# Decoder block: causal self-attention, cross-attention and feed-forward with layer norms

A Trainium2 kernel in raw Bass, and a series of changes to it. Each change is traced through the code, then its result is given.

The kernel runs one transformer decoder block on 2 x 1024 tokens of 256 channels, with causal self-attention, cross-attention to 77 context positions and a feed-forward layer. Queries and keys are split into three bf16 parts by ACT, DVE and Pool, sent through DRAM by SP and stacked in `stacks`, so that PE can form scores from 96 part rows plus three shift rows. Each `Attention` object builds one list, `pe`, of chunks, shifts, row products, norms, scores and products; PE, ACT, DVE, Pool and SP all walk that same list. Eight head groups per attention share PSUM banks and `probs` slots, and `heads_out` is divided by softmax sums that travel through DRAM as reciprocals. Counting semaphores such as `max_full`, `max_read`, `split_v`, `split_p` and `bias_added` order the engines.

## The inputs

The reference program's inputs, by name, type and shape:

~~~text
x: float32 [2, 1024, 256]
ctx_1024: float32 [2, 77, 256]
L0_xattn_Wq_s: float32 [16, 256, 16]
L0_xattn_bq_s: float32 [16, 16]
L0_xattn_Wk_s: float32 [16, 256, 16]
L0_xattn_bk_s: float32 [16, 16]
L0_xattn_Wv_s: float32 [16, 256, 16]
L0_xattn_bv_s: float32 [16, 16]
L0_xattn_W1: float32 [256, 256]
L0_xattn_b1: float32 [256]
L0_xattn_g1: float32 [256]
L0_xattn_be1: float32 [256]
L0_xattn_Wq_c: float32 [16, 256, 16]
L0_xattn_bq_c: float32 [16, 16]
L0_xattn_Wk_c: float32 [16, 256, 16]
L0_xattn_bk_c: float32 [16, 16]
L0_xattn_Wv_c: float32 [16, 256, 16]
L0_xattn_bv_c: float32 [16, 16]
L0_xattn_W2: float32 [256, 256]
L0_xattn_b2: float32 [256]
L0_xattn_g2: float32 [256]
L0_xattn_be2: float32 [256]
L0_xattn_g3: float32 [256]
L0_xattn_be3: float32 [256]
L0_xattn_Wf1: float32 [256, 1024]
L0_xattn_bf1: float32 [1024]
L0_xattn_Wf2: float32 [1024, 256]
L0_xattn_bf2: float32 [256]
~~~

## The kernel

This version passes the check below. Parts that the changes do not touch are left out, as marked.

~~~python
from contextlib import ExitStack
import concourse.bass as bass
from concourse import mybir
ALU = mybir.AluOpType
ACT = mybir.ActivationFunctionType
AX = mybir.AxisListType
F32 = mybir.dt.float32
F32R = mybir.dt.float32r
BF16 = mybir.dt.bfloat16
P = 128
B, T, C, H, D = 2, 1024, 256, 16, 16
S_CTX = 77
FF = 4 * C
EPS = 1e-5
HI, LO = 0, 1
PASSES = [(HI, HI), (HI, LO), (LO, HI)]
KC = C // P
CHUNK = 512
CT = CHUNK // P
NCH = B * T // CHUNK
TILES = T // P
GH = 4
NG = B * H // GH
GW = GH * D
PARTS = 3
QP = [0, 0, 0, 1, 1, 2]
KP = [0, 1, 2, 0, 1, 0]
ROWS = D * len(QP)
ROWS_S = ROWS + PARTS
SCALE = float(D) ** 0.5
NEG = -1e30
BANK = 512
M_BANKS = 3
S_BANKS = 3
P_SLOTS = 3
BQ_S, BK_S, BQ_C, BK_C, G1, BE1, G2, BE2, G3, BE3, BF1 = 0, 2, 4, 6, 8, 10, 12, 14, 16, 18, 20
NCOLS = 20 + FF // P
BV_S, B1, BV_C, B2, BF2 = range(5)
W1, WQ_C, W2 = 0, C, 2 * C
class Attention:
    def __init__(self, causal, keys, buffers, lead, gap, rows):
# ... lines 42 to 57 left out
            keys_t = (t + 1) * P if causal else keys
            for s in range(0, keys_t, BANK):
                w = min(BANK, keys_t - s)
                nh = min(BANK // w, GH)
                self.chunks += [(t, h, nh, s, w) for h in range(0, GH, nh)]
        if causal:
            ends = [max(u for u, (ui, _, _) in enumerate(self.units) if ui == step) for step in (2, 3, 3, 3, 5)]
            self.moves = dict(zip(("loaded", "inverted", "stored", "spread", "divided"), ((1, u) for u in ends)))
        else:
            self.moves = {"loaded": (2, 4), "inverted": (3, 0), "stored": (3, 1), "spread": (3, 3), "divided": (3, 6)}
        self.order(lead, gap, rows)
    def order(self, lead, gap, rows):
        def spread(costs):
            total, at, out = sum(costs), 0.0, []
            for c in costs:
                out.append(at / total)
                at += c
            return out
        unit_at = spread([self.unit_width(u) + BANK for u in range(len(self.units))])
        chunk_at = spread([nh * w + 64 for _, _, nh, _, w in self.chunks])
        stream = [(g + chunk_at[c], ("chunk", g, c)) for g in range(NG) for c in range(len(self.chunks))]
        stream += [(g + 1 + gap, ("shift", g)) for g in range(NG)]
        for n, (first, second, normed) in enumerate(rows):
            stream += [(first + lead, ("rows", n, 0)), (second + lead, ("rows", n, 1)), (normed + lead, ("norm", n))]
        stream.sort(key=lambda e: e[0])
        self.pe, self.uses = [], []
        def use(what):
            if what[0] == "norm":
                self.pe.append(what)
                return
            self.pe.append(("m", len(self.uses)))
            self.uses.append(what)
        for g in range(NG):
            for u, (ui, h, k) in enumerate(self.units):
                while stream and stream[0][0] <= g + unit_at[u] + lead:
                    use(stream.pop(0)[1])
                self.pe.append(("score", g, u))
                if u + 1 == len(self.units) or self.units[u + 1][0] != ui:
                    if ui:
                        self.pe.append(("product", g, ui - 1))
                    elif g:
                        self.pe.append(("product", g - 1, self.n_steps - 1))
        for _, what in stream:
            use(what)
        self.pe.append(("product", NG - 1, self.n_steps - 1))
        self.use_at = {what: i for i, what in enumerate(self.uses)}
# ... lines 104 to 106 left out
    def unit_index(self, g, ui):
        return g * len(self.units) + sum(u[0] < ui for u in self.units)
    def behind(self, what, g, u):
        lag, unit = self.moves[what]
        return g - lag if g >= lag and u == unit else None
    def left(self, what):
        return range(NG - self.moves[what][0], NG)
    def step_end(self, g, u):
        ui = self.units[u][0]
        return ui if u + 1 == len(self.units) or self.units[u + 1][0] != ui else None
    def masks(self, g, ui):
        return self.kt * g + sum(len(pieces) for pieces, _ in self.steps[:ui + 1])
    def probs_slot(self, g, ui):
        return (self.n_steps * g + ui + (not self.causal)) % P_SLOTS
SELF = Attention(True, T, buffers=3, lead=1.35, gap=0.12, rows=[(6.8, 6.9, 7.15), (7.3, 7.4, 7.6)])
CROSS = Attention(False, S_CTX, buffers=5, lead=2.3, gap=0.5, rows=[(7.05, 7.15, 7.55), (7.6, 7.7, 7.99)])
SELF_EARLY = [14, 18, 22, 26, 30, 36, 44]
CROSS_EARLY = [12, 16]
def at_least(eng, sem, value):
    if not isinstance(value, int) or value > 0:
        eng.wait_ge(sem, value)
def build(nc, x, w_qkv, w_ctx, w_mid, w_f1, w_f2, ctx_t, cols, rows, out):
    x_d = x.rearrange("b t c -> (b t) c").rearrange("(n p) c -> p n c", p=P)
    out_d = out.rearrange("b t c -> (b t) c").rearrange("(n p) c -> p n c", p=P)
    q_dram = nc.dram_tensor("q_parts", (PARTS, NG, GW, T), BF16).ap()
    k_dram = nc.dram_tensor("k_parts", (PARTS, NG, GW, T), BF16).ap()
    qc_dram = nc.dram_tensor("qc_parts", (PARTS, NG, GW, T), BF16).ap()
    heads_dram = nc.dram_tensor("heads", (2, NG, GH, 2 * D, T), F32).ap()
    recip_dram = nc.dram_tensor("recip_rows", (2, NG // 2, 2 * GH, T), F32).ap()
    kc_dram = nc.dram_tensor("kc_parts", (PARTS, NG, GW, S_CTX), BF16).ap()
    with ExitStack() as ctx:
        def sb(name, shape, dt=F32):
            return ctx.enter_context(nc.sbuf_tensor(name, shape, dt))
        def sem(name):
            return ctx.enter_context(nc.semaphore(name))
# ... lines 142 to 157 left out
        with ExitStack() as self_only:
            arena_v = self_only.enter_context(nc.sbuf_tensor("arena_v", [P, NG * TILES * GW], F32))
# ... lines 160 to 181 left out
        with ExitStack() as attention_only:
            stacks = attention_only.enter_context(nc.sbuf_tensor("stacks", [ROWS_S, 6, GH, T], BF16))
            arena_p = attention_only.enter_context(nc.sbuf_tensor("arena_p", [P, P_SLOTS * GH * T], F32))
        q_stack = stacks[:, 0:5, :, :]
        k_self = stacks[:, 3:6, :, :]
        k_ctx = stacks[:, 5, :, :].rearrange("p h t -> p (h t)")[:, 0:NG * GH * S_CTX]\
            .rearrange("p (g h t) -> p g h t", g=NG, h=GH)
        probs = arena_p[:, :].rearrange("p (s h t) -> p s h t", s=P_SLOTS, h=GH)
        wf2r = sb("wf2r", [P, 2, FF // P, C], F32R)
        hid_r = sb("hid_r", [P, 2, FF // P, CHUNK], F32R)
        xn_r = sb("xn_r", [P, 2, 2, KC, CHUNK], F32R)
        sb("scratch_place", [P, 4 * 1024])
        wqkv_r = sb("wqkv_r", [P, 2, KC, 3 * C], F32R)
        at = [4 * 1024]
        def scratch(*shape):
            n = 1
            for s in shape:
                n *= s
            a = arena_p[:, at[0]:at[0] + n]
# ... lines 201 to 209 left out
        ps = ctx.enter_context(nc.psum_tensor("ps", [P, 8, 512], F32))
# ... lines 211 to 221 left out
        tp_full, tp_read = sem("tp_full"), sem("tp_read")
        ring_full = sem("ring_full")
        acc_full, acc_read = sem("acc_full"), sem("acc_read")
        split_a, split_v, split_p = sem("split_a"), sem("split_v"), sem("split_p")
        parts_out = [sem(f"parts_out{s}") for s in range(4)]
        wf1_halves, wf2_halves = sem("wf1_halves"), sem("wf2_halves")
        wqkv_halves, xn_low_a = sem("wqkv_halves"), sem("xn_low_a")
        xn_full, xn_low = sem("xn_full"), sem("xn_low")
        hid_full, hid_done, hid_low = sem("hid_full"), sem("hid_done"), sem("hid_low")
        out_done = sem("out_done")
        class Sems:
            def __init__(self, pre, a):
                s = lambda name: sem(f"{pre}_{name}")
# ... lines 235 to 257 left out
        U_KC, U_QC, U_H = 4 * NCH, 4 * NCH + 2, 4 * NCH + 2 + 2 * NCH
        def split_unit(u):
            if u < U_KC:
                n, s = divmod(u, 4)
                dst, c0 = (q_dram, BQ_S) if s < 2 else (k_dram, BK_S)
                hh = s % 2
            elif u < U_QC:
                hh = u - U_KC
                d = [kc_dram[:, 4 * b + 2 * hh:4 * b + 2 * hh + 2, :, :] for b in range(B)]
                return B * S_CTX, BK_C + hh, [(a.rearrange("p g r t -> (g r) p t"), b * S_CTX, S_CTX)
                                              for b, a in enumerate(d)]
            else:
                n, hh = divmod(u - U_QC, 2)
                dst, c0 = qc_dram, BQ_C
            b, t0 = n // 2, (n % 2) * CHUNK
            a = dst[:, 4 * b + 2 * hh:4 * b + 2 * hh + 2, :, t0:t0 + CHUNK]
            return CHUNK, c0 + hh, [(a.rearrange("p g r t -> (g r) p t"), 0, CHUNK)]
        def parts_landed(u):
            return 16 * sum(2 if U_KC <= v < U_QC else 1 for v in range(u % 4, u + 1, 4))
        def unit_bank(u):
            if u < U_KC:
                return (2, 6, 7, 2)[u % 4]
            return (2, 6)[u % 2] if u < U_H else 2 + u % 4
        block = ctx.enter_context(nc.Block())
        @block.sync
        def _(sp):
# ... lines 284 to 294 left out
            def store_parts(u):
                width, _, dsts = split_unit(u)
                sp.wait_ge(split_p, u + 1)
                for dst, c0, w in dsts:
                    sp.dma_start(dst, parts[:, u % 4, :, c0:c0 + w]).then_inc(parts_out[u % 4], 16)
            def load_blocks(src, dst, which, gs, arrived):
                for blk in range(len(QP)):
                    sp.dma_start(dst[blk * D:(blk + 1) * D],
# ... lines 303 to 310 left out
            def attention(a, s, lo, hi=None):
                def load_shift(g):
                    sp.wait_ge(s.max_read, a.use_at["shift", g] + 1)
                    for k in range(PARTS):
                        n = GH * TILES
                        dst = q_stack[ROWS + k:ROWS + k + 1, g % a.nb, :, :]
                        sp.dma_start(dst.rearrange("o h (i t) -> o (h i) t", t=P), shift_t[k * n:(k + 1) * n, :])\
                            .then_inc(s.shift_in[g % a.nb], 16)
                def load_heads(g):
                    if g % 2 == 0:
                        return
                    sp.wait_ge(s.heads_stored, 16 * (g + 1))
                    at_least(sp, s.heads_done, g // 2)
                    src = heads_dram[0 if a.causal else 1, g - 1:g + 1].rearrange("g h r t -> (g h) r t")
                    sp.dma_start(sums[:, :], src[:, D, :].rearrange("h (s c) -> h s c", c=sums.shape[1]))\
                        .then_inc(s.heads_in, 16)
                    sp.dma_start(heads_out[:, g // 2, :], src[:, 0:D, :]).then_inc(s.heads_in, 16)
                def store_recips(g):
                    if g % 2 == 0:
                        return
                    sp.wait_ge(s.recips_done, g // 2 + 1)
                    dst = recip_dram[0 if a.causal else 1, g // 2]
                    sp.dma_start(dst.rearrange("h (s c) -> (h s) c", c=sums.shape[1]), sums[:, :])\
                        .then_inc(s.recips_stored, 16)
                def spread_recips(g):
                    if g % 2 == 0:
                        return
                    dst = recip_dram[0 if a.causal else 1, g // 2]
                    sp.wait_ge(s.recips_stored, 16 * (g // 2 + 1))
                    at_least(sp, s.heads_done, g // 2)
                    sp.dma_start(recips[:, :], dst.rearrange("h (o t) -> h o t", o=1).to_broadcast([2 * GH, D, T]))\
                        .then_inc(s.recips_in, 16)
                for op, *what in a.pe[lo:hi]:
                    if op == "m" and a.uses[what[0]][0] == "shift":
                        load_shift(a.uses[what[0]][1])
                    if op == "score" and a.behind("loaded", *what) is not None:
                        load_heads(a.behind("loaded", *what))
                    if op == "score" and a.behind("stored", *what) is not None:
                        store_recips(a.behind("stored", *what))
                    if op == "score" and a.behind("spread", *what) is not None:
                        spread_recips(a.behind("spread", *what))
                    if a.causal and op == "score" and what[0] == NG - 1 and a.step_end(*what) == 1:
                        sp.wait_ge(S1.v_set, NG)
                        sp.dma_start(wf1, w_f1.rearrange("(k p) n -> p k n", p=P)).then_inc(ff_in, 16)
                        sp.dma_start(wf2, w_f2.rearrange("(k p) n -> p k n", p=P)).then_inc(ff_in, 16)
                    if op == "score" and what[1] + 1 == len(a.units):
                        if what[0] + a.nb < NG:
                            load_stacks(a, s, what[0] + a.nb)
                        if a.causal and what[0] == NG - 3:
                            sp.wait_ge(S1.scores, len(a.units) * (NG - 2))
                            load_blocks(kc_dram, k_ctx.rearrange("p g h t -> p (g h) t"), KP, slice(0, NG), S2.k_in)
                if hi is None:
                    for g in range(NG):
                        if g in a.left("loaded"):
                            load_heads(g)
                        if g in a.left("stored"):
                            store_recips(g)
                        if g in a.left("spread"):
                            spread_recips(g)
            def wait_parts(units):
                for slot in range(4):
                    sp.wait_ge(parts_out[slot], parts_landed(max(u for u in range(units) if u % 4 == slot)))
            for u in range(U_QC):
                if u == 2 * NCH:
# ... lines 375 to 379 left out
            load_stacks(SELF, S1, 2)
            wait_parts(U_QC)
            attention(SELF, S1, 0)
            for n in range(NCH):
# ... lines 384 to 387 left out
                if n == 1:
                    wait_parts(U_QC + NCH)
                if n >= 1 and n < NCH - 1:
                    load_stacks(CROSS, S2, 2 * n - 2)
# ... lines 392 to 402 left out
        def _(pool):
            c = [0]
            def made(ins, n=1):
                ins.then_inc(consts, 1)
                c[0] += 1
            made(pool.memset(identf[:, :], 0.0))
            made(pool.memset(identb[:, :], 0.0))
            made(pool.memset(maskb[:, :], 0.0))
            made(pool.memset(neghalf[:, :], -0.5))
            pool.wait_ge(consts, 4)
            for m in (identf, identb):
                made(pool.affine_select(out=m[:, :], in_=m[:, :], compare_op=ALU.not_equal, fill=1.0, base=0,
                                        pattern=[[-1, P]], channel_multiplier=1))
            made(pool.affine_select(out=maskb[:, :], in_=maskb[:, :], compare_op=ALU.is_ge, fill=NEG, base=0,
                                    pattern=[[-1, P]], channel_multiplier=1))
            def ln_root(k):
                pool.wait_ge(ln_var, k + 1)
                pool.tensor_scalar(veps[:, k % 2, :], mean_var[:, k % 2, :, 1], EPS, None, ALU.add)\
                    .then_inc(ln_veps, 1)
                pool.wait_ge(ln_veps, k + 1)
                pool.tensor_tensor(rstd[:, k % 2, :], veps[:, k % 2, :], neghalf[:, :], ALU.pow)\
                    .then_inc(ln_rstd, 1)
            def add_bias(k):
                n = k % NCH
                r = (B1, B2, BF2)[k // NCH]
                pool.wait_ge(ln_done, CT * (k + 1))
                if k == 0:
                    pool.wait_ge(row_in, 16)
                for j in range(CT):
                    xt = xs[:, n * CT + j, :]
                    ins = pool.tensor_tensor(xt, xt, row[:, r, :], ALU.add)
                ins.then_inc(bias_added, 1)
            def third_parts(*units):
                for u in units:
                    width, _, _ = split_unit(u)
                    p = parts[:, u % 4, :, 0:width]
                    pool.wait_ge(split_v, 2 * u + 2)
                    pool.tensor_tensor(p[:, 2, :], rest[:, u % 2, 0:width], p[:, 1, :], ALU.subtract)\
                        .then_inc(split_p, 1)
            def weight_halves(high, low, w, done):
                pool.tensor_copy(high, w).then_inc(done, 1)
                pool.wait_ge(done, 1)
                pool.tensor_tensor(low, w, high, ALU.subtract).then_inc(done, 1)
            def attention(a, s, lo=0, hi=None):
                def set_v(g):
                    pool.wait_ge(acc_read, 2 * a_at["v", 1 + 2 * (g // (NG // B))] + 2 if a.causal
                                 else 2 * a_at["vc", 0] + 2)
                    if a.causal:
                        at_least(pool, s.pv, a.n_steps * (g - 2))
                        src = v_self[:, g, :, :].rearrange("p i (h d) -> p i h d", d=D)
                        dst = v_group[:, g % 3, :, :, 0:D]
                    else:
                        src = v_ctx[:, :, :].rearrange("p g (h d) -> p g h d", d=D)
                        dst = v_group[0:S_CTX, 0, :, :, 0:D]
                    pool.tensor_copy(dst, src).then_inc(s.v_set, 1)
                def split_shift(g):
                    pool.wait_ge(s.maxima, g + 1)
                    m = max_a[:, g % 2, :, :].rearrange("p h i -> p (h i)")
                    base = 5 * g
                    pool.tensor_scalar(neg_m[:, :], m, -1.0, None, ALU.mult).then_inc(s.shift_step, 1)
                    pool.wait_ge(s.shift_step, base + 1)
                    pool.tensor_copy(shift[:, 0, :], neg_m[:, :]).then_inc(s.shift_step, 1)
                    pool.wait_ge(s.shift_step, base + 2)
                    pool.tensor_tensor(neg_r[:, :], neg_m[:, :], shift[:, 0, :], ALU.subtract)\
                        .then_inc(s.shift_step, 1)
                    pool.wait_ge(s.shift_step, base + 3)
                    pool.tensor_copy(shift[:, 1, :], neg_r[:, :]).then_inc(s.shift_step, 1)
                    pool.wait_ge(s.shift_step, base + 4)
                    pool.tensor_tensor(shift[:, 2, :], neg_r[:, :], shift[:, 1, :], ALU.subtract)\
                        .then_inc(s.shift_step, 1)
                def mask(g, ui):
                    pool.wait_ge(s.exps, a.unit_index(g, ui + 1))
                    for i, q0, w, off in a.steps[ui][0]:
                        blk = probs[:, a.probs_slot(g, ui), :, off:off + P]
                        pool.affine_select(out=blk, in_=blk, compare_op=ALU.is_ge, fill=0.0, base=0,
                                           pattern=[[0, GH], [1, P]], channel_multiplier=-1).then_inc(s.masked, 1)
                if lo == 0:
                    set_v(0)
                for op, *what in a.pe[lo:hi]:
                    if op == "m" and a.uses[what[0]] == ("chunk", a.uses[what[0]][1], len(a.chunks) - 1):
                        g = a.uses[what[0]][1]
                        split_shift(g)
                        if not a.causal and g in (NG - 5, NG - 4):
                            add_bias(NCH + 2 + g - (NG - 5))
                        if not a.causal and g == NG - 1:
                            pool.wait_ge(ff_in, 32)
                            weight_halves(*wf1r, wf1, wf1_halves)
                    if op == "norm":
                        ln_root((NCH if a.causal else 2 * NCH) + what[0])
                    if op == "score" and a.causal and a.step_end(*what) is not None:
                        mask(what[0], a.step_end(*what))
                        if a.step_end(*what) == 0 and what[0] + 1 < NG:
                            set_v(what[0] + 1)
            made(pool.memset(v_group[:, :, :, :, D:32], 1.0))
            def low_half(k):
                for kc in range(KC):
                    pool.wait_ge(tp_read, 2 * k + kc + 1)
                    pool.tensor_tensor(xn_r[:, LO, k % 2, kc, :], xn_t[:, k % 2, kc, :], xn_r[:, HI, k % 2, kc, :],
                                       ALU.subtract).then_inc(xn_low_a, 1)
            ln_root(0)
            ln_root(1)
            low_half(0)
            ln_root(2)
            low_half(1)
            add_bias(0)
            third_parts(*range(0, 4))
            low_half(2)
            ln_root(3)
            add_bias(1)
            third_parts(*range(4, 8))
            low_half(3)
            add_bias(2)
            third_parts(*range(8, 12))
            add_bias(3)
            pool.wait_ge(bias_added, NCH)
            made(pool.memset(k_self[ROWS:ROWS_S, :, :, :], 1.0))
            pool.wait_ge(consts, 9)
            third_parts(*range(12, U_QC))
            attention(SELF, S1)
            add_bias(NCH)
            add_bias(NCH + 1)
            third_parts(*range(U_QC, U_QC + 4))
            ln_root(NCH + 2)
            ln_root(NCH + 3)
# ... lines 527 to 529 left out
            attention(CROSS, S2, CROSS_EARLY[1])
            pool.wait_ge(S2.pv, CROSS.n_steps * NG)
            weight_halves(wf2r[:, HI], wf2r[:, LO], wf2, wf2_halves)
            add_bias(2 * NCH)
# ... lines 534 to 538 left out
        def _(act):
            def copy_norm(k):
                i, p = k, k % 2
                gcol, bcol = ((G1, BE1), (G2, BE2), (G3, BE3))[k // NCH]
                for kc in range(KC):
                    act.wait_ge(tp_full, 2 * i + kc + 1)
                    if kc == 0 and 2 <= k < NCH:
                        act.wait_ge(acc_full, 2 * a_at["v", k - 2] + 2)
                    if kc == 0 and NCH + 2 <= k < 2 * NCH:
                        act.wait_ge(ring_full, U_QC + 2 * (k - NCH - 2) + 2)
                    if kc == 0 and 2 * NCH + 2 <= k:
                        act.wait_ge(ring_full, U_H + 8 * (k - 2 * NCH - 2) + 8)
                        act.wait_ge(xn_low, KC * (k - 2 * NCH - 1))
                    if kc == 0 and 2 <= k < NCH:
                        act.wait_ge(xn_low_a, KC * (k - 1))
                    if k >= 2 * NCH or k < NCH:
                        nc.scalar.activation(xn_r[:, HI, p, kc, :], ps[:, kc, :], ACT.Identity,
                                             scale=col[:, gcol + kc:gcol + kc + 1],
                                             bias=col[:, bcol + kc:bcol + kc + 1]).then_inc(xn_full, 1)
                    nc.scalar.activation(xn_t[:, p, kc, :], ps[:, kc, :], ACT.Identity,
                                         scale=col[:, gcol + kc:gcol + kc + 1],
                                         bias=col[:, bcol + kc:bcol + kc + 1]).then_inc(tp_read, 1)
            def split(u):
                width, c, _ = split_unit(u)
                src = ps[:, unit_bank(u), 0:width]
                act.wait_ge(ring_full, u + 1)
                at_least(act, split_v, 2 * (u - 2) + 1)
                nc.scalar.activation(full[:, u % 2, 0:width], src, ACT.Identity, bias=col[:, c:c + 1])\
                    .then_inc(split_a, 1)
                if u >= 4:
                    act.wait_ge(parts_out[u % 4], parts_landed(u - 4))
                nc.scalar.activation(parts[:, u % 4, 0, 0:width], src, ACT.Identity, bias=col[:, c:c + 1])\
                    .then_inc(split_a, 1)
            def attention(a, s):
                def exp(g, u):
                    ui, h, k = a.units[u]
                    unit, width = len(a.units) * g + u, a.unit_width(u)
                    if u == 0 or a.units[u - 1][0] != ui:
                        at_least(act, s.pv, a.n_steps * g + ui - P_SLOTS + 1)
                    act.wait_ge(s.scores, unit + 1)
                    nc.scalar.activation(probs[0:a.kp, a.probs_slot(g, ui), h, k * BANK:k * BANK + width],
                                         ps[0:a.kp, unit % S_BANKS, 0:width], ACT.Exp, scale=SCALE)\
                        .then_inc(s.exps, 1)
                def copy_out(g):
                    act.wait_ge(s.pv, a.n_steps * (g + 1))
                    at_least(act, s.heads_stored, 16 * g)
                    nc.scalar.activation(out_t[:, :], out_region, ACT.Copy).then_inc(s.out_copied, 1)
                def store_out(g):
                    act.wait_ge(s.out_copied, g + 1)
                    act.dma_start(heads_dram[0 if a.causal else 1, g].rearrange("h r t -> (h r) t"), out_t[:, :])\
                        .then_inc(s.heads_stored, 16)
                copied = None
                for op, *what in a.pe:
                    if op == "score":
                        exp(*what)
                        if copied is not None:
                            store_out(copied)
                            copied = None
                    if op == "score" and a.step_end(*what) == 0 and what[0]:
                        copied = what[0] - 1
                        copy_out(copied)
                if copied is not None:
                    store_out(copied)
                if not a.causal:
                    copy_norm(2 * NCH)
                copy_out(NG - 1)
                store_out(NG - 1)
            act.wait_ge(wqkv_in, 16)
            nc.scalar.activation(wqkv_r[:, HI], wqkv, ACT.Copy).then_inc(wqkv_halves, 1)
            act.wait_ge(col_in, 16)
            for k in range(NCH):
                copy_norm(k)
                if k:
                    for u in range(4):
                        split(4 * (k - 1) + u)
            for u in range(4):
                split(4 * (NCH - 1) + u)
            for u in range(2):
                split(U_KC + u)
            act.wait_ge(split_p, U_QC)
            act.wait_ge(acc_full, 2 * a_at["vc", 0] + 2)
            act.wait_ge(tp_full, 2 * NCH)
            attention(SELF, S1)
            copy_norm(NCH)
            copy_norm(NCH + 1)
            for n in range(NCH):
                if n >= 2:
                    copy_norm(NCH + n)
                for u in range(2):
                    split(U_QC + 2 * n + u)
            act.wait_ge(split_p, U_H)
            act.wait_ge(ring_full, U_H)
            attention(CROSS, S2)
            def hidden(n):
                if n:
                    act.wait_ge(acc_full, 2 * a_at["f", n - 1] + 2)
                for f in range(FF // P):
                    u = U_H + n * (FF // P) + f
                    act.wait_ge(ring_full, u + 1)
                    nc.scalar.activation(hid_r[:, HI, f, :], ps[:, 2 + u % 4, :], ACT.Relu,
                                         bias=col[:, BF1 + f:BF1 + f + 1]).then_inc(hid_full, 1)
# ... lines 640 to 647 left out
        def _(pe):
            def turn_norm(k):
                i, p = k, k % 2
                pe.wait_ge(ln_done, CT * (k + 1))
                for kc in range(KC):
                    at_least(pe, tp_read, 2 * (i - 1) + kc + 1)
                    for j in range(CT):
                        ins = nc.tensor.transpose(ps[:, kc, j * P:(j + 1) * P], xn[:, p, j, kc * P:(kc + 1) * P],
                                                  identf[:, :])
                    ins.then_inc(tp_full, 1)
            def ring_free(u):
                if u < U_KC:
# ... lines 660 to 662 left out
                    elif c == 3 or c == 0 and n:
                        pe.wait_ge(split_a, 2 * (u - 3 if c else u - 1) + 2)
                elif u < U_QC:
                    if u == U_KC:
                        pe.wait_ge(split_a, 2 * U_KC)
                    else:
                        pe.wait_ge(acc_read, 2 * a_at["v", NCH - 1] + 1)
                elif u < U_H:
                    n, hh = divmod(u - U_QC, 2)
                    if hh and n >= 2:
                        pe.wait_ge(acc_read, 2 * a_at["w", 2 * NCH - 1] + 1)
                    if n:
                        pe.wait_ge(split_a, 2 * (u - 2) + 2)
                elif u - 4 >= U_H:
                    pe.wait_ge(hid_done, u - 4 - U_H + 1)
            def project(u, k, weights, rhs, width, n_terms=KC):
                ring_free(u)
                for t in range(n_terms):
                    ins = nc.tensor.matmul(ps[:, unit_bank(u), 0:width], weights(t), rhs(t),
                                           start=(t == 0), stop=(t == n_terms - 1))
                ins.then_inc(ring_full, 1)
            def rows_product(key, lhs_t, rhs, n_k):
                i = a_at[key]
                for half in range(2):
                    at_least(pe, acc_read, 2 * (i - 1) + half + 1)
                    if key[0] == "v":
                        pe.wait_ge(split_a, 2 * (4 * key[1] + 1 + half) + 2)
                    if half == 0 and key == ("w", NCH + 2):
                        pe.wait_ge(split_a, 2 * (U_QC + 3) + 2)
                    for j in (2 * half, 2 * half + 1):
                        for k in range(n_k):
                            ins = nc.tensor.matmul(acc[:, j, :], lhs_t(k, j), rhs(k), start=(k == 0),
                                                   stop=(k == n_k - 1))
                    ins.then_inc(acc_full, 1)
            def qkv(n):
                p = n % 2
                if n == 0:
                    pe.wait_ge(wqkv_halves, 2)
                pe.wait_ge(xn_low_a, KC * (n + 1))
                terms = [(kc, hw, hx) for kc in range(KC) for hw, hx in PASSES]
                for s in range(4):
                    project(4 * n + s, n, lambda t: wqkv_r[:, terms[t][1], terms[t][0], s * P:(s + 1) * P],
                            lambda t: xn_r[:, terms[t][2], p, terms[t][0], :], CHUNK, len(terms))
                    if n == NCH - 1:
                        attention(SELF, S1, SELF_EARLY[s], SELF_EARLY[s + 1])
                rows_product(("v", n), lambda t, j: xn_r[:, terms[t][2], p, terms[t][0], j * P:(j + 1) * P],
                             lambda t: wqkv_r[:, terms[t][1], terms[t][0], 2 * C:3 * C], len(terms))
            def context():
                pe.wait_ge(ctx_in, 32)
                for hh in range(2):
                    project(U_KC + hh, 0, lambda kc: wctx[:, kc, hh * P:(hh + 1) * P], lambda kc: ctxt[:, kc, :],
                            B * S_CTX)
                i = a_at["vc", 0]
                pe.wait_ge(acc_read, 2 * i)
                pe.wait_ge(split_a, 2 * U_QC)
                for b in range(B):
                    for kc in range(KC):
                        ins = nc.tensor.matmul(acc[0:S_CTX, 2 * b, :], ctxt[:, kc, b * S_CTX:(b + 1) * S_CTX],
                                               wctx[:, kc, C:2 * C], start=(kc == 0), stop=(kc == KC - 1))
                    ins.then_inc(acc_full, 1)
            def attention(a, s, lo, hi=None):
                def k_rows(n, g, h, lo, hi):
                    return (k_self[0:n, g % a.nb, h, lo:hi] if a.causal else k_ctx[0:n, g, h, lo:hi])
                def chunk(use, g, c):
                    t, h0, nh, s0, w = a.chunks[c]
                    if c == 0:
                        pe.wait_ge(s.q_in[g % a.nb], 16 * len(QP) * (1 + a.causal) * (g // a.nb + 1))
                        if g == 0 and not a.causal:
                            pe.wait_ge(s.k_in, 16 * len(KP))
                    diagonal = a.causal and s0 + w == (t + 1) * P
                    for h in range(h0, h0 + nh):
# ... lines 734 to 879 left out
        def _(dve):
# ... lines 881 to 890 left out
            def ln_apply(k):
                n, p = k % NCH, k % 2
                dve.wait_ge(ln_rstd, k + 1)
                if 2 <= k < NCH or NCH + 2 <= k < 2 * NCH or 2 * NCH + 2 <= k:
                    dve.wait_ge(tp_full, 2 * (k - 2) + 2)
                for j in range(CT):
                    nc.vector.tensor_scalar(xn[:, p, j, :], xs[:, n * CT + j, :], mean_var[:, p, j, 0:1],
                                            rstd[:, p, j:j + 1], ALU.subtract, ALU.mult).then_inc(ln_done, 1)
            def split(u):
                width, _, _ = split_unit(u)
                p, f = parts[:, u % 4, :, 0:width], full[:, u % 2, 0:width]
                r = rest[:, u % 2, 0:width]
                dve.wait_ge(split_a, 2 * u + 2)
                at_least(dve, split_p, u - 1)
                nc.vector.tensor_tensor(r, f, p[:, 0, :], ALU.subtract).then_inc(split_v, 1)
                dve.wait_ge(split_v, 2 * u + 1)
                nc.vector.tensor_copy(p[:, 1, :], r).then_inc(split_v, 1)
# ... lines 908 to 926 left out
            def attention(a, s, lo, hi=None):
                def chunk(use, g, c):
                    t, h0, nh, s0, w = a.chunks[c]
                    p = g % 2
                    if c == 0:
                        at_least(dve, s.shift_step, 5 * (g - 2) + 1)
                        at_least(dve, s.maxima, g - 1)
                    dst = max_b[:, p, h0:h0 + nh, t - 4:t - 3] if s0 else max_a[:, p, h0:h0 + nh, t:t + 1]
                    nc.vector.tensor_reduce(dst, m_bank(use)[:, 0:nh * w].rearrange("p (h w) -> p h w", h=nh),
                                            AX.X, ALU.max).then_inc(s.max_read, 1)
                    if c + 1 == len(a.chunks):
                        dve.wait_ge(s.max_read, use + 1)
                        late = max_a[:, p, :, 4:8]
                        nc.vector.tensor_tensor(late, late, max_b[:, p, :, :] if a.causal else late, ALU.max)\
                            .then_inc(s.maxima, 1)
                def shift_rows(use, g):
                    if g:
                        dve.wait_ge(s.shift_in[(g - 1) % a.nb], 16 * PARTS * ((g - 1) // a.nb + 1))
                    src = m_bank(use).bitcast(BF16)[0:PARTS * GH * TILES, 0:P]
                    nc.vector.tensor_copy(shift_t[:, :], src).then_inc(s.max_read, 1)
                def rows(use, n, half):
                    norm = (NCH if a.causal else 2 * NCH) + n
                    dve.wait_ge(bias_added, norm - NCH + 1)
                    add_half(m_bank(use).rearrange("p (j c) -> p j c", c=C), n, half).then_inc(s.max_read, 1)
                    if half:
                        dve.wait_ge(s.max_read, use + 1)
                        ln_sums(norm)
                def invert_sums(g):
                    if g % 2 == 0:
                        return
                    dve.wait_ge(s.heads_in, 32 * (g // 2 + 1))
                    nc.vector.reciprocal(sums[:, :], sums[:, :]).then_inc(s.recips_done, 1)
                def divide_heads(g):
                    if g % 2 == 0:
                        return
                    dve.wait_ge(s.recips_in, 16 * (g // 2 + 1))
                    o = heads_out[:, g // 2, :]
                    nc.vector.tensor_tensor(o, o, recips[:, :], ALU.mult).then_inc(s.heads_done, 1)
                for op, *what in a.pe[lo:hi]:
                    if op == "score" and a.behind("inverted", *what) is not None:
                        invert_sums(a.behind("inverted", *what))
                    if op == "score" and a.behind("divided", *what) is not None:
                        divide_heads(a.behind("divided", *what))
                    if op == "norm":
                        ln_apply((NCH if a.causal else 2 * NCH) + what[0])
                    if op != "m":
                        continue
                    use = what[0]
                    kind, *of = a.uses[use]
                    dve.wait_ge(s.max_full, use + 1)
                    {"chunk": chunk, "shift": shift_rows, "rows": rows}[kind](use, *of)
                return invert_sums, divide_heads
            for n in range(3):
                dve.wait_ge(x_in[n], 16)
                ln_sums(n)
                ln_apply(n)
                if n == 0:
                    dve.wait_ge(wqkv_halves, 1)
                    nc.vector.tensor_tensor(wqkv_r[:, LO], wqkv, wqkv_r[:, HI], ALU.subtract)\
                        .then_inc(wqkv_halves, 1)
            dve.wait_ge(row_in, 16)
            for n in range(3):
                for u in range(4):
                    split(4 * n + u)
                add_v(n)
                if n == 0:
                    dve.wait_ge(x_in[3], 16)
                    ln_sums(3)
                    ln_apply(3)
            attention(SELF, S1, 0, SELF_EARLY[0])
            for u in range(4):
                attention(SELF, S1, SELF_EARLY[u], SELF_EARLY[u + 1])
                split(4 * (NCH - 1) + u)
            add_v(NCH - 1)
            attention(SELF, S1, SELF_EARLY[4], SELF_EARLY[5])
            for u in range(2):
                split(U_KC + u)
            for b in range(B):
                dve.wait_ge(acc_full, 2 * a_at["vc", 0] + b + 1)
                nc.vector.tensor_tensor(v_ctx[:, 4 * b:4 * b + 4, :],
                                        acc[0:S_CTX, 2 * b, :].rearrange("p (g c) -> p g c", g=4),
                                        row[0:S_CTX, BV_C, :].rearrange("p (g c) -> p g c", g=4), ALU.add)\
                    .then_inc(acc_read, 1)
            invert_sums, divide_heads = attention(SELF, S1, SELF_EARLY[5])
            dve.wait_ge(S1.pv, SELF.n_steps * NG)
            split(U_QC)
            invert_sums(NG - 1)
# ... lines 1014 to 1026 left out
            def xn_low_half(n):
                k = 2 * NCH + n
                for kc in range(KC):
                    dve.wait_ge(tp_read, 2 * k + kc + 1)
                    nc.vector.tensor_tensor(xn_r[:, LO, k % 2, kc, :], xn_t[:, k % 2, kc, :],
                                            xn_r[:, HI, k % 2, kc, :], ALU.subtract).then_inc(xn_low, 1)
            def hidden_low_halves(n, fs):
                for f in fs:
                    u = n * (FF // P) + f
                    dve.wait_ge(hid_done, u + 1)
                    nc.vector.tensor_tensor(hid_r[:, LO, f, :], full[:, (U_H + u) % 2, :], hid_r[:, HI, f, :],
                                            ALU.subtract).then_inc(hid_low, 1)
            if NG - 3 in CROSS.left("inverted"):
                invert_sums(NG - 3)
            xn_low_half(0)
            for n in range(NCH):
                if n == 0:
                    hidden_low_halves(n, range(0, 1))
                    divide_heads(NG - 3)
                    hidden_low_halves(n, range(1, 4))
# ... lines 1047 to 1060 left out
def kernel(x, ctx_1024, **w):
# ... lines 1062 to 1065 left out
    def flat(name):
        return w[name].transpose(1, 0, 2).reshape(C, H * D)
# ... lines 1068 to 1083 left out
    args = [nc.dram_tensor(f"in_{k}", v.shape, mybir.dt.from_np(v.dtype), kind="ExternalInput").ap()
            for k, v in arrays.items()]
    out = nc.dram_tensor("out", (B, T, C), F32, kind="ExternalOutput").ap()
# ... lines 1087 to 1090 left out
~~~

## The check

Each version is built for the chip and then run in the instruction-level simulator with its race detector on. The run must end, and the outputs must be finite and agree with the reference within bounds. A version can fail by a data race (a PSUM bank conflict among them), a semaphore race, a deadlock, NaN or inf, wrong values, a read of memory that it has not written, or a refusal by the build. The simulator fills memory that was never written with NaN and refuses most reads of bytes that still belong to an earlier tile.

## Change 1, to the kernel above

~~~diff
--- before.py
+++ after.py
@@ -61,10 +61,10 @@
                 nh = min(BANK // w, GH)
                 self.chunks += [(t, h, nh, s, w) for h in range(0, GH, nh)]
         if causal:
-            ends = [max(u for u, (ui, _, _) in enumerate(self.units) if ui == step) for step in (2, 3, 3, 3, 5)]
-            self.moves = dict(zip(("loaded", "inverted", "stored", "spread", "divided"), ((1, u) for u in ends)))
+            ends = [max(u for u, (ui, _, _) in enumerate(self.units) if ui == step) for step in (2, 3, 5)]
+            self.moves = dict(zip(("loaded", "inverted", "divided"), ((1, u) for u in ends)))
         else:
-            self.moves = {"loaded": (2, 4), "inverted": (3, 0), "stored": (3, 1), "spread": (3, 3), "divided": (3, 6)}
+            self.moves = {"loaded": (2, 4), "inverted": (2, 7), "divided": (3, 6)}
         self.order(lead, gap, rows)
     def order(self, lead, gap, rows):
         def spread(costs):
@@ -119,7 +119,8 @@
     def probs_slot(self, g, ui):
         return (self.n_steps * g + ui + (not self.causal)) % P_SLOTS
 SELF = Attention(True, T, buffers=3, lead=1.35, gap=0.12, rows=[(6.8, 6.9, 7.15), (7.3, 7.4, 7.6)])
-CROSS = Attention(False, S_CTX, buffers=5, lead=2.3, gap=0.5, rows=[(7.05, 7.15, 7.55), (7.6, 7.7, 7.99)])
+CROSS = Attention(False, S_CTX, buffers=5, lead=2.3, gap=0.5, rows=[(6.9, 7.0, 7.45), (7.5, 7.6, 7.99)])
+POOL_SPLITS = 16
 SELF_EARLY = [14, 18, 22, 26, 30, 36, 44]
 CROSS_EARLY = [12, 16]
 def at_least(eng, sem, value):
@@ -325,17 +326,13 @@
                     sp.dma_start(sums[:, :], src[:, D, :].rearrange("h (s c) -> h s c", c=sums.shape[1]))\
                         .then_inc(s.heads_in, 16)
                     sp.dma_start(heads_out[:, g // 2, :], src[:, 0:D, :]).then_inc(s.heads_in, 16)
-                def store_recips(g):
+                def spread_recips(g):
                     if g % 2 == 0:
                         return
                     sp.wait_ge(s.recips_done, g // 2 + 1)
                     dst = recip_dram[0 if a.causal else 1, g // 2]
                     sp.dma_start(dst.rearrange("h (s c) -> (h s) c", c=sums.shape[1]), sums[:, :])\
                         .then_inc(s.recips_stored, 16)
-                def spread_recips(g):
-                    if g % 2 == 0:
-                        return
-                    dst = recip_dram[0 if a.causal else 1, g // 2]
                     sp.wait_ge(s.recips_stored, 16 * (g // 2 + 1))
                     at_least(sp, s.heads_done, g // 2)
                     sp.dma_start(recips[:, :], dst.rearrange("h (o t) -> h o t", o=1).to_broadcast([2 * GH, D, T]))\
@@ -345,10 +342,8 @@
                         load_shift(a.uses[what[0]][1])
                     if op == "score" and a.behind("loaded", *what) is not None:
                         load_heads(a.behind("loaded", *what))
-                    if op == "score" and a.behind("stored", *what) is not None:
-                        store_recips(a.behind("stored", *what))
-                    if op == "score" and a.behind("spread", *what) is not None:
-                        spread_recips(a.behind("spread", *what))
+                    if op == "score" and a.behind("inverted", *what) is not None:
+                        spread_recips(a.behind("inverted", *what))
                     if a.causal and op == "score" and what[0] == NG - 1 and a.step_end(*what) == 1:
                         sp.wait_ge(S1.v_set, NG)
                         sp.dma_start(wf1, w_f1.rearrange("(k p) n -> p k n", p=P)).then_inc(ff_in, 16)
@@ -363,9 +358,7 @@
                     for g in range(NG):
                         if g in a.left("loaded"):
                             load_heads(g)
-                        if g in a.left("stored"):
-                            store_recips(g)
-                        if g in a.left("spread"):
+                        if g in a.left("inverted"):
                             spread_recips(g)
             def wait_parts(units):
                 for slot in range(4):
@@ -432,6 +425,15 @@
                     xt = xs[:, n * CT + j, :]
                     ins = pool.tensor_tensor(xt, xt, row[:, r, :], ALU.add)
                 ins.then_inc(bias_added, 1)
+            def split(*units):
+                for u in units:
+                    width, _, _ = split_unit(u)
+                    p, rr = parts[:, u % 4, :, 0:width], rest[:, u % 2, 0:width]
+                    pool.wait_ge(split_a, 2 * u + 2)
+                    pool.tensor_tensor(rr, full[:, u % 2, 0:width], p[:, 0, :], ALU.subtract).then_inc(split_v, 1)
+                    pool.wait_ge(split_v, 2 * u + 1)
+                    pool.tensor_copy(p[:, 1, :], rr).then_inc(split_v, 1)
+                    third_parts(u)
             def third_parts(*units):
                 for u in units:
                     width, _, _ = split_unit(u)
@@ -517,7 +519,8 @@
             pool.wait_ge(bias_added, NCH)
             made(pool.memset(k_self[ROWS:ROWS_S, :, :, :], 1.0))
             pool.wait_ge(consts, 9)
-            third_parts(*range(12, U_QC))
+            third_parts(*range(12, POOL_SPLITS))
+            split(*range(POOL_SPLITS, U_QC))
             attention(SELF, S1)
             add_bias(NCH)
             add_bias(NCH + 1)
@@ -996,11 +999,10 @@
             attention(SELF, S1, 0, SELF_EARLY[0])
             for u in range(4):
                 attention(SELF, S1, SELF_EARLY[u], SELF_EARLY[u + 1])
-                split(4 * (NCH - 1) + u)
+                if 4 * (NCH - 1) + u < POOL_SPLITS:
+                    split(4 * (NCH - 1) + u)
             add_v(NCH - 1)
             attention(SELF, S1, SELF_EARLY[4], SELF_EARLY[5])
-            for u in range(2):
-                split(U_KC + u)
             for b in range(B):
                 dve.wait_ge(acc_full, 2 * a_at["vc", 0] + b + 1)
                 nc.vector.tensor_tensor(v_ctx[:, 4 * b:4 * b + 4, :],
@@ -1036,8 +1038,6 @@
                     dve.wait_ge(hid_done, u + 1)
                     nc.vector.tensor_tensor(hid_r[:, LO, f, :], full[:, (U_H + u) % 2, :], hid_r[:, HI, f, :],
                                             ALU.subtract).then_inc(hid_low, 1)
-            if NG - 3 in CROSS.left("inverted"):
-                invert_sums(NG - 3)
             xn_low_half(0)
             for n in range(NCH):
                 if n == 0:
~~~

Pool takes over the splits of units 16 and 17 from DVE, and the reciprocal store and spread merge into one step, with cross inversions and rows placed earlier. Two things are to be checked: whether `split_v`, now counted by two engines, passes each threshold only when that unit's `rest` and `parts` are ready, and whether the waits on `heads_in`, `recips_done` and `recips_stored` form no cycle.

DVE splits units 0 to 15 and raises `split_v` twice per unit, to 32. Pool's `third_parts(15)` waits for `2 * u + 2` = 32, and only afterwards does Pool's `split(16)` raise 33 and 34, so the two engines' counts cannot mix. For the reciprocals, `load_heads` stands at an earlier score than "inverted", where DVE runs `invert_sums` and SP waits on `recips_done`; `recips_stored` is SP's own DMA. No cycle forms there.

The buffer `rest[:, u % 2, 0:width]` has two entries. `third_parts(14)` reads entry 0 and raises `split_p` to 15; `split(16)` overwrites entry 0. DVE's own `split` has `at_least(dve, split_p, u - 1)`, 15 for unit 16, but Pool's waits before that write only for `split_a` at 34. ACT reaches 34 after `split_v` 29 and the landing of unit 12, and `split_v` 32 proves only `split_p` 14, through DVE's `split(15)`.

Unit 14's read therefore has no semaphore before the write. On a chip each Q7 core finishes its share before its next instruction, as the Trainium skill's GPSIMD page states, so only the detector's rule is broken.

Verdict: it fails with a data race.

Result: the version failed with a data race.

~~~text
RaceCondition: Single-core race (core 0)
WRITE(arena_p) without proper synchronization with prior op READ(arena_p) which is Pool instruction #61, but this WRITE is only synchronized with Pool instructions through #60.
Prior Instruction I-545 :  PL TensorTensor wait:S[split_v]>=30 out=[dt.bfloat16@parts_set+4096:[[6144, 128], [1, 512]]] in=[dt.float32@arena_p_set+7168:[[12288, 128], [1, 512]], dt.bfloat16@parts_set+3584:[[6144, 128], [1, 512]]] op=AluOpType.subtract  update:S[split_p]++1
Current Instruction I-549 :  PL TensorTensor wait:S[split_a]>=34 out=[dt.float32@arena_p_set+7168:[[12288, 128], [1, 154]]] in=[dt.float32@arena_p_set+6144:[[12288, 128], [1, 154]], dt.bfloat16@parts_set:[[6144, 128], [1, 154]]] op=AluOpType.subtract  update:S[split_v]++1
~~~

## Change 2, to the kernel above

~~~diff
--- before.py
+++ after.py
@@ -61,10 +61,10 @@
                 nh = min(BANK // w, GH)
                 self.chunks += [(t, h, nh, s, w) for h in range(0, GH, nh)]
         if causal:
-            ends = [max(u for u, (ui, _, _) in enumerate(self.units) if ui == step) for step in (2, 3, 3, 3, 5)]
-            self.moves = dict(zip(("loaded", "inverted", "stored", "spread", "divided"), ((1, u) for u in ends)))
+            ends = [max(u for u, (ui, _, _) in enumerate(self.units) if ui == step) for step in (2, 3, 5)]
+            self.moves = dict(zip(("loaded", "inverted", "divided"), ((1, u) for u in ends)))
         else:
-            self.moves = {"loaded": (2, 4), "inverted": (3, 0), "stored": (3, 1), "spread": (3, 3), "divided": (3, 6)}
+            self.moves = {"loaded": (2, 4), "inverted": (2, 7), "divided": (3, 6)}
         self.order(lead, gap, rows)
     def order(self, lead, gap, rows):
         def spread(costs):
@@ -119,7 +119,7 @@
     def probs_slot(self, g, ui):
         return (self.n_steps * g + ui + (not self.causal)) % P_SLOTS
 SELF = Attention(True, T, buffers=3, lead=1.35, gap=0.12, rows=[(6.8, 6.9, 7.15), (7.3, 7.4, 7.6)])
-CROSS = Attention(False, S_CTX, buffers=5, lead=2.3, gap=0.5, rows=[(7.05, 7.15, 7.55), (7.6, 7.7, 7.99)])
+CROSS = Attention(False, S_CTX, buffers=5, lead=2.3, gap=0.5, rows=[(6.9, 7.0, 7.45), (7.5, 7.6, 7.99)])
 SELF_EARLY = [14, 18, 22, 26, 30, 36, 44]
 CROSS_EARLY = [12, 16]
 def at_least(eng, sem, value):
@@ -325,17 +325,13 @@
                     sp.dma_start(sums[:, :], src[:, D, :].rearrange("h (s c) -> h s c", c=sums.shape[1]))\
                         .then_inc(s.heads_in, 16)
                     sp.dma_start(heads_out[:, g // 2, :], src[:, 0:D, :]).then_inc(s.heads_in, 16)
-                def store_recips(g):
+                def spread_recips(g):
                     if g % 2 == 0:
                         return
                     sp.wait_ge(s.recips_done, g // 2 + 1)
                     dst = recip_dram[0 if a.causal else 1, g // 2]
                     sp.dma_start(dst.rearrange("h (s c) -> (h s) c", c=sums.shape[1]), sums[:, :])\
                         .then_inc(s.recips_stored, 16)
-                def spread_recips(g):
-                    if g % 2 == 0:
-                        return
-                    dst = recip_dram[0 if a.causal else 1, g // 2]
                     sp.wait_ge(s.recips_stored, 16 * (g // 2 + 1))
                     at_least(sp, s.heads_done, g // 2)
                     sp.dma_start(recips[:, :], dst.rearrange("h (o t) -> h o t", o=1).to_broadcast([2 * GH, D, T]))\
@@ -345,10 +341,8 @@
                         load_shift(a.uses[what[0]][1])
                     if op == "score" and a.behind("loaded", *what) is not None:
                         load_heads(a.behind("loaded", *what))
-                    if op == "score" and a.behind("stored", *what) is not None:
-                        store_recips(a.behind("stored", *what))
-                    if op == "score" and a.behind("spread", *what) is not None:
-                        spread_recips(a.behind("spread", *what))
+                    if op == "score" and a.behind("inverted", *what) is not None:
+                        spread_recips(a.behind("inverted", *what))
                     if a.causal and op == "score" and what[0] == NG - 1 and a.step_end(*what) == 1:
                         sp.wait_ge(S1.v_set, NG)
                         sp.dma_start(wf1, w_f1.rearrange("(k p) n -> p k n", p=P)).then_inc(ff_in, 16)
@@ -363,9 +357,7 @@
                     for g in range(NG):
                         if g in a.left("loaded"):
                             load_heads(g)
-                        if g in a.left("stored"):
-                            store_recips(g)
-                        if g in a.left("spread"):
+                        if g in a.left("inverted"):
                             spread_recips(g)
             def wait_parts(units):
                 for slot in range(4):
@@ -1036,8 +1028,6 @@
                     dve.wait_ge(hid_done, u + 1)
                     nc.vector.tensor_tensor(hid_r[:, LO, f, :], full[:, (U_H + u) % 2, :], hid_r[:, HI, f, :],
                                             ALU.subtract).then_inc(hid_low, 1)
-            if NG - 3 in CROSS.left("inverted"):
-                invert_sums(NG - 3)
             xn_low_half(0)
             for n in range(NCH):
                 if n == 0:
~~~

Storing and spreading the reciprocals become one SP step at the "inverted" position, and cross attention's inversions and rows move earlier. Two things are to be checked: whether SP, waiting in `spread_recips` on `recips_done` and `recips_stored`, holds back nothing that DVE needs to reach `invert_sums`, and whether each odd group, NG - 3 included, is inverted once and divided before a row product reads its `heads_out`.

SP waits in `spread_recips` on `recips_done`, which DVE raises in `invert_sums` at the same score. DVE gets there with uses that PE issues at earlier entries and with `load_heads`, which SP issues earlier: unit 4 against 7 in CROSS, step 2 against 3 in SELF. Unit 7 also carries `load_stacks(a, s, what[0] + a.nb)`, but only in groups 0 to 2, while `behind` yields odd groups at 3, 5 and 7. `recips_stored` counts SP's own DMA, and the `heads_done` it needs for group 5, 2, comes from scores (4, 6) and (6, 6).

NG is 8. Lag 2 inverts groups 1, 3 and 5 at (3, 7), (5, 7) and (7, 7), and `left` holds 6 and 7. The removed test for NG - 3 would be false, so group 5 is inverted once. Group 3, the last of batch 0, is divided at (6, 6). The first row half, at 6.9, is taken before score (7, 0), since eight equal units put (6, 7) at 6.875. Group 5 is divided later by `divide_heads(NG - 3)`, after `recips_in` reaches 48.

Verdict: it passes the check.

Result: the version passed the check.

## Change 3, on top of change 2

~~~diff
--- before.py
+++ after.py
@@ -120,7 +120,7 @@
         return (self.n_steps * g + ui + (not self.causal)) % P_SLOTS
 SELF = Attention(True, T, buffers=3, lead=1.35, gap=0.12, rows=[(6.8, 6.9, 7.15), (7.3, 7.4, 7.6)])
 CROSS = Attention(False, S_CTX, buffers=5, lead=2.3, gap=0.5, rows=[(6.9, 7.0, 7.45), (7.5, 7.6, 7.99)])
-SELF_EARLY = [14, 18, 22, 26, 30, 36, 44]
+SELF_EARLY = [0, 6, 12, 19, 26, 36, 46]
 CROSS_EARLY = [12, 16]
 def at_least(eng, sem, value):
     if not isinstance(value, int) or value > 0:
@@ -414,16 +414,17 @@
                 pool.wait_ge(ln_veps, k + 1)
                 pool.tensor_tensor(rstd[:, k % 2, :], veps[:, k % 2, :], neghalf[:, :], ALU.pow)\
                     .then_inc(ln_rstd, 1)
-            def add_bias(k):
+            def add_bias(k, tiles=range(CT)):
                 n = k % NCH
                 r = (B1, B2, BF2)[k // NCH]
                 pool.wait_ge(ln_done, CT * (k + 1))
-                if k == 0:
+                if k < NCH:
                     pool.wait_ge(row_in, 16)
-                for j in range(CT):
+                for j in tiles:
                     xt = xs[:, n * CT + j, :]
                     ins = pool.tensor_tensor(xt, xt, row[:, r, :], ALU.add)
-                ins.then_inc(bias_added, 1)
+                if CT - 1 in tiles:
+                    ins.then_inc(bias_added, 1)
             def third_parts(*units):
                 for u in units:
                     width, _, _ = split_unit(u)
@@ -485,7 +486,11 @@
                         mask(what[0], a.step_end(*what))
                         if a.step_end(*what) == 0 and what[0] + 1 < NG:
                             set_v(what[0] + 1)
+                        elif what[0] * CT + a.step_end(*what) - 1 < NCH * CT and a.step_end(*what) <= CT:
+                            add_bias(what[0], [a.step_end(*what) - 1])
             made(pool.memset(v_group[:, :, :, :, D:32], 1.0))
+            pool.wait_ge(consts, 8)
+            made(pool.memset(k_self[ROWS:ROWS_S, :, :, :], 1.0))
             def low_half(k):
                 for kc in range(KC):
                     pool.wait_ge(tp_read, 2 * k + kc + 1)
@@ -496,18 +501,12 @@
             low_half(0)
             ln_root(2)
             low_half(1)
-            add_bias(0)
             third_parts(*range(0, 4))
             low_half(2)
             ln_root(3)
-            add_bias(1)
             third_parts(*range(4, 8))
             low_half(3)
-            add_bias(2)
             third_parts(*range(8, 12))
-            add_bias(3)
-            pool.wait_ge(bias_added, NCH)
-            made(pool.memset(k_self[ROWS:ROWS_S, :, :, :], 1.0))
             pool.wait_ge(consts, 9)
             third_parts(*range(12, U_QC))
             attention(SELF, S1)
~~~

The `B1` additions move tile by tile into Pool's self-attention loop, the ones in `k_self` are set near Pool's start, and `SELF_EARLY` is recut. Two things are to be checked: whether the `k_self[ROWS:ROWS_S]` bytes have no other user once `consts` reaches 8, and whether PE and DVE, cut at the new `SELF_EARLY`, never wait on each other in a cycle through `max_full` and `max_read`.

Four memsets, three `affine_select` calls and the `v_group` memset bring `consts` to 8. The `k_self` memset then writes partitions 96 to 98 of slots 3 to 5 of `stacks`. SP's self-attention shift rows go to slots 0 to 2, and `load_blocks` ends at row 95, so the bytes themselves are free. PE and DVE walk the one list `a.pe`, cut at indices from `SELF_EARLY`; each use keeps its number, so `max_full` and `max_read` keep their counts and order.

What follows the memset on Pool is `ln_root(0)`: a wait on `ln_var`, which DVE raises from `x`, and a `tensor_scalar` into `veps` on all 128 partitions. The wait for `consts` at 9 comes only before `third_parts(*range(12, U_QC))`. Q7 core k serves partitions 16k to 16k + 15 of every instruction. Counted from the instruction's first partition, the memset's three partitions from 96 fall to core 0; in `tensor_scalar` partitions 96 to 111 belong to core 6.

The Trainium skill's GPSIMD page gives that share, and says that consecutive Pool instructions are no barrier between cores. Core 6 can start while core 0 is still storing 12,288 elements per partition, so two cores write inside the same 16 partitions, at different bytes, with no order between them, which the detector counts as a race.

Verdict: it fails with a data race.

Result: the version failed with a data race.

~~~text
RaceCondition: Serialization hazard (Pool instruction with Q7 core 0 writing SBUF partitions 96-111 then Pool instruction with Q7 core 6 writing SBUF partitions 96-111): the earlier instruction is Pool instruction #14 and engine Pool is only synchronized with Pool instructions through #13 when the current instruction issues; two Q7 cores both reading, or both writing, the same 16 SBUF partitions at the same time can corrupt data and hang the Pool engine (seen on trn2 hardware). Make the Pool engine wait for the earlier instruction's completion before it issues the current one.
Earlier instruction:
I-461 :  PL Memset wait:S[consts]>=8 out=[dt.bfloat16@stacks_set+2371584:[[24576, 3], [1, 12288]]] mode=Const constant=16256  update:S[consts]++1
Current instruction:
[cut]
~~~

## Change 4, on top of change 2

~~~diff
--- before.py
+++ after.py
@@ -414,16 +414,17 @@
                 pool.wait_ge(ln_veps, k + 1)
                 pool.tensor_tensor(rstd[:, k % 2, :], veps[:, k % 2, :], neghalf[:, :], ALU.pow)\
                     .then_inc(ln_rstd, 1)
-            def add_bias(k):
+            def add_bias(k, tiles=range(CT)):
                 n = k % NCH
                 r = (B1, B2, BF2)[k // NCH]
                 pool.wait_ge(ln_done, CT * (k + 1))
-                if k == 0:
+                if k < NCH:
                     pool.wait_ge(row_in, 16)
-                for j in range(CT):
+                for j in tiles:
                     xt = xs[:, n * CT + j, :]
                     ins = pool.tensor_tensor(xt, xt, row[:, r, :], ALU.add)
-                ins.then_inc(bias_added, 1)
+                if CT - 1 in tiles:
+                    ins.then_inc(bias_added, 1)
             def third_parts(*units):
                 for u in units:
                     width, _, _ = split_unit(u)
@@ -485,6 +486,8 @@
                         mask(what[0], a.step_end(*what))
                         if a.step_end(*what) == 0 and what[0] + 1 < NG:
                             set_v(what[0] + 1)
+                        elif what[0] * CT + a.step_end(*what) - 1 < NCH * CT and a.step_end(*what) <= CT:
+                            add_bias(what[0], [a.step_end(*what) - 1])
             made(pool.memset(v_group[:, :, :, :, D:32], 1.0))
             def low_half(k):
                 for kc in range(KC):
@@ -496,17 +499,13 @@
             low_half(0)
             ln_root(2)
             low_half(1)
-            add_bias(0)
             third_parts(*range(0, 4))
             low_half(2)
             ln_root(3)
-            add_bias(1)
             third_parts(*range(4, 8))
             low_half(3)
-            add_bias(2)
             third_parts(*range(8, 12))
-            add_bias(3)
-            pool.wait_ge(bias_added, NCH)
+            pool.wait_ge(split_p, 12)
             made(pool.memset(k_self[ROWS:ROWS_S, :, :, :], 1.0))
             pool.wait_ge(consts, 9)
             third_parts(*range(12, U_QC))
~~~

The `B1` additions move tile by tile into Pool's self-attention loop, and the memset of ones in `k_self` waits on `split_p` instead of `bias_added`. Two things are to be checked: whether each `xs` tile gets `B1` exactly once with `bias_added` counted before DVE's `rows` adds to it, and whether the `k_self[ROWS:ROWS_S]` memset is ordered against every other access to those bytes.

CT and NCH are 4. The `elif` admits step ends 1 to 4 while `what[0] * CT + a.step_end(*what) - 1` is below 16, so groups 0 to 3 reach sixteen distinct tiles `n * CT + j`. Step end 0 takes `set_v` in groups 0 to 6 and gives 27 in group 7. `bias_added` rises once per group, at tile 3; each Q7 core is strict FIFO by the Trainium skill's TensorE page, so the count covers tiles 0 to 2. DVE's `rows` waits for `norm - NCH + 1`, which is n + 1 in SELF, and `ln_done` puts the norm's reads of `xs` before the addition.

The memset covers partitions 96 to 98 of `stacks` slots 3 to 5. `split_p` 12 comes from `third_parts(11)`, Pool's last instruction before it, and `consts` 9 (four, three, one and this one) holds Pool's next instruction. `load_blocks` ends at row 95. Scores pair those ones with shift rows, which SP sends only after `wait_parts(U_QC)`; that needs `split_p` 18, and Pool reaches 18 only past `consts` 9. The memset remains the ninth increment, so a wait for that count keeps its meaning.

Verdict: it passes the check.

Result: the version passed the check.

## Change 5, to the kernel above

~~~diff
--- before.py
+++ after.py
@@ -118,7 +118,7 @@
         return self.kt * g + sum(len(pieces) for pieces, _ in self.steps[:ui + 1])
     def probs_slot(self, g, ui):
         return (self.n_steps * g + ui + (not self.causal)) % P_SLOTS
-SELF = Attention(True, T, buffers=3, lead=1.35, gap=0.12, rows=[(6.8, 6.9, 7.15), (7.3, 7.4, 7.6)])
+SELF = Attention(True, T, buffers=3, lead=1.35, gap=0.12, rows=[(6.7, 6.8, 7.05), (7.2, 7.3, 7.5)])
 CROSS = Attention(False, S_CTX, buffers=5, lead=2.3, gap=0.5, rows=[(7.05, 7.15, 7.55), (7.6, 7.7, 7.99)])
 SELF_EARLY = [14, 18, 22, 26, 30, 36, 44]
 CROSS_EARLY = [12, 16]
~~~

Self-attention's two row products and their norms are scheduled 0.1 of a group earlier in `SELF.pe`. Two things are to be checked: whether PE, DVE and SP agree on each use's bank and count in `max_full` and `max_read` where the first row half falls beside the last "shift", and whether Pool's `ln_root` wait at the earlier "norm" holds back no `mask` that its own inputs depend on.

`order` sorts one stream; PE, DVE, Pool and SP read the one `uses`, and SP also `use_at`. With lead 1.35 the first row half has key 8.05, the shift of group 7 has 7 + 1 + 0.12 = 8.12, and the second half has 8.15, so the shift takes the use number between the halves. DVE waits for `s.max_full` at `use + 1`, reads `m_bank(use)`, and raises `max_read` once in `chunk`, `shift_rows` and `rows` alike. SP's `load_shift` waits for `a.use_at["shift", g] + 1`, so it counts the row half too. That half needs `bias_added` 1, raised before Pool's loop, and batch 0, whose last group, 3, is divided during group 4. SP is thus not held in a circle.

The first norm, at key 8.40, falls in group 7. `ln_root(4)` waits for `ln_var` 5, from `ln_sums(norm)` at the second half, an earlier entry. Products before the norm need masks, but `("product", g, ui - 1)` follows the scores of step `ui`, while Pool runs `mask(g, ui - 1)` at the end of step `ui - 1`. Pool has issued every such mask before it waits.

Verdict: it passes the check.

Result: the version passed the check.
